# A change to a kernel

A Trainium2 kernel in raw Bass. Each change is traced through the code before it is run; then its result is given, and at the end why.

## The inputs

From the reference program:

~~~python
kernel_name = 'mk_xattn_ffn_d2_seqx_r8_2cc354'
~~~

The reference program's inputs, by name, type and shape:

~~~text
x: float32 [2, 512, 128]
ctx_1024: float32 [2, 77, 128]
L0_xattn_Wq: float32 [128, 128]
L0_xattn_bq: float32 [128]
L0_xattn_Wk: float32 [128, 128]
L0_xattn_bk: float32 [128]
L0_xattn_Wv: float32 [128, 128]
L0_xattn_bv: float32 [128]
L0_xattn_scale: float32 [1, 1, 128]
L0_ffn_Wr: float32 [8, 128]
L0_ffn_W1: float32 [8, 512, 128]
L0_ffn_W2: float32 [8, 128, 256]
L1_xattn_Wq: float32 [128, 128]
L1_xattn_Wkv: float32 [128, 256]
L1_ffn_W1: float32 [512, 128]
L1_ffn_b1: float32 [512]
L1_ffn_W2: float32 [128, 512]
L1_ffn_b2: float32 [128]
~~~

## The kernel

This version passes the check below. Parts that the changes do not touch are left out, as marked.

~~~python
import concourse.bass as bass
from concourse import mybir
from contextlib import ExitStack
import numpy as np
P = 128
B, N_TOK, C = 2, 512, 128
CTX = 77
HEADS = 16
HEAD_DIM = C // HEADS
EXPERTS, FFN = 8, 256
TILES = N_TOK // P
CHUNKS_PER_EXPERT = FFN // P
CHUNKS = EXPERTS * CHUNKS_PER_EXPERT
FF1 = 4 * C
# ... lines 15 to 20 stand in the diff
PACK = {}
_at = 0
for _name, _width in (("ctxT", B * CTX), ("Wkv0", 2 * C), ("Wq0", C), ("scale_bq", 2), ("ident", C),
                      ("Wkv1", 2 * C), ("Wq1T", C), ("WrT", EXPERTS), ("b1", FF1_CHUNKS), ("b2", 1),
                      ("kv_mask", KV_COLS), ("iota", EXPERTS)):
    PACK[_name] = (_at, _at + _width)
    _at += _width
PACK_COLS = _at
ROW_COLS = 2 * 2 * C + C
def build(nc, x, pack, rows, w1, w2, ternary_w, out):
# ... lines 31 to 33 left out
    with ctx:
        def sb(name, shape, dt=f32):
            return ctx.enter_context(nc.sbuf_tensor(name, shape, dt))
        def sem(name):
            return ctx.enter_context(nc.semaphore(name))
        def bank(name):
            return ctx.enter_context(nc.psum_tensor(name, [P, 512], f32))
        def per_half(name, shape, dt=f32):
            return [sb(f"{name}_{h}", shape, dt) for h in range(B)]
        small = sb("small", [P, PACK_COLS])
        row_sb = sb("row_sb", [1, ROW_COLS])
        w1_raw = sb("w1_raw", [P, RAW, 2 * FFN])
        w2_raw = sb("w2_raw", [P, RAW, CHUNKS_PER_EXPERT, C])
        tw_raw = sb("tw_raw", [P, 2, FF1])
        x_in = per_half("x_in", [P, TILES, C])
        def packed(name):
            a, b = PACK[name]
            return small[:, a:b]
        ctxT, ident = packed("ctxT"), packed("ident")
        w1_hi = sb("w1_hi", [P, EXPERTS, 2 * FFN], f32r)
        w1_lo = sb("w1_lo", [P, EXPERTS, 2 * FFN], f32r)
# ... lines 55 to 59 left out
        ones = sb("ones", [P, P])
# ... lines 61 to 96 left out
        xn1T = per_half("xn1T", [P, N_TOK])
        q_relu = [sb("q_relu", [P, N_TOK])] * B
        q_act = [sb("q_act", [P, N_TOK])] * B
        q_sq = per_half("q_sq", [P, N_TOK])
        q_cube = per_half("q_cube", [P, N_TOK])
        q_six = per_half("q_six", [P, N_TOK])
        q_rec = per_half("q_rec", [P, TILES])
        q_ratio = per_half("q_ratio", [P, TILES])
        q_inv = per_half("q_inv", [P, TILES])
# ... lines 106 to 113 stand in the diff
        top8_at = per_half("top8_at", [P, TILES, 8], u32)
        gap = per_half("gap", [P, TILES])
        gap_tanh = per_half("gap_tanh", [P, TILES])
        top_w = per_half("top_w", [P, 2, TILES])
        pick = per_half("pick", [P, 2, TILES, EXPERTS])
        pick_w = per_half("pick_w", [P, 2, TILES, EXPERTS])
        route = per_half("route", [P, TILES, EXPERTS])
        route_hl = per_half("route_hl", [P, TILES, 2 * EXPERTS], f32r)
        routeT = per_half("routeT", [2 * EXPERTS, N_TOK], f32r)
        moeT = [sb("moeT", [P, N_TOK])] * B
        x2 = per_half("x2", [P, TILES, C])
        xn3T = [sb("xn3T", [P, N_TOK])] * B
        s_max = per_half("s_max", [P, TILES])
        s_shift = [sb("s_shift", [P, TILES, CTX])] * B
        s_exp = per_half("s_exp", [P, TILES, CTX])
        s_sum = per_half("s_sum", [P, TILES])
        s_inv = per_half("s_inv", [P, TILES])
        probsT = [sb("probsT", [CTX, N_TOK])] * B
        x3 = x1
        xn4_hi = per_half("xn4_hi", [P, N_TOK], f32r)
        xn4_lo = per_half("xn4_lo", [P, N_TOK], f32r)
        yT = q_six
        SG, SW, AB, HL = 3, 3, 3, 4
        silu_g = [sb(f"silu_g_{i}", [P, N_TOK]) for i in range(SG)]
        gated = [sb(f"gated_{i}", [P, N_TOK]) for i in range(SW)]
        hid = [sb(f"hid_{i}", [P, N_TOK]) for i in range(AB)]
        hid_hi = [sb(f"hid_hi_{i}", [P, N_TOK], f32r) for i in range(HL)]
        hid_lo = [sb(f"hid_lo_{i}", [P, N_TOK], f32r) for i in range(HL)]
        route_b = [sb(f"route_b_{i}", [P, N_TOK]) for i in range(2)]
        gelu = [q_relu[0], q_act[0], q_sq[0], q_sq[1]]
        gelu_hi, gelu_lo = hid_hi, hid_lo
        gate_ps = [bank("gate_ps_0"), bank("gate_ps_1")]
        val_ps = [bank("val_ps_0"), bank("val_ps_1")]
        acc_ps = bank("acc_ps")
# ... lines 148 to 153 stand in the diff
        small_in, rows_in, tw_in = sem("small_in"), sem("rows_in"), sem("tw_in")
        x_loaded = [sem(f"x_loaded_{h}") for h in range(B)]
        w1_in = [sem(f"w1_in_{e}") for e in range(EXPERTS)]
        w2_in = [sem(f"w2_in_{e}") for e in range(EXPERTS)]
        ones_set, powers_set, v_ones_set = sem("ones_set"), sem("powers_set"), sem("v_ones_set")
        scale_row_ps, scale_read = sem("scale_row_ps"), sem("scale_read")
        sp_ln_ready, sp_ready = sem("sp_ln_ready"), sem("sp_ready")
        kv_ps_ready, kv_read = sem("kv_ps_ready"), sem("kv_read")
        k_div_ready, k_sq_ready, k_cube_ready, k_six_ready = (
            sem("k_div_ready"), sem("k_sq_ready"), sem("k_cube_ready"), sem("k_six_ready"))
        k_ratio_ready, k_factor_ready, k_feat_ready = (
            sem("k_ratio_ready"), sem("k_factor_ready"), sem("k_feat_ready"))
        kvh_ps_ready, kvh_ready = sem("kvh_ps_ready"), sem("kvh_ready")
        k1T_ps_ready, k1T_ready = sem("k1T_ps_ready"), sem("k1T_ready")
        wqk_ps_ready, wqk_ready = sem("wqk_ps_ready"), sem("wqk_ready")
        v1_ps_ready, v1_ready = sem("v1_ps_ready"), sem("v1_ready")
        abs_ready, abs_ps_ready, tern_ready, select_ready = (
            sem("abs_ready"), sem("abs_ps_ready"), sem("tern_ready"), sem("select_ready"))
        w_hi_ready, w_lo_ready = sem("w_hi_ready"), sem("w_lo_ready")
        var_ready, rstd_ready, ln_ready, lnT_ps_ready = (
            [sem(f"{name}_{i}") for i in LN] for name in ("var_ready", "rstd_ready", "ln_ready", "lnT_ps_ready"))
        xn1T_ready, q_ps_ready, q_relu_ready, q_act_ready = (
            sem("xn1T_ready"), sem("q_ps_ready"), sem("q_relu_ready"), sem("q_act_ready"))
        q_sq_ready, q_cube_ready, q_six_ready = (
# ... lines 178 to 184 stand in the diff
            sem("route_ready"), sem("routeT_ps_ready"), sem("routeT_ready"))
        spread_ready, route_b_ready = sem("spread_ready"), sem("route_b_ready")
        gate_ready, val_ready = sem("gate_ready"), sem("val_ready")
        silu_ready, gated_ready, hid_ready = sem("silu_ready"), sem("gated_ready"), sem("hid_ready")
        hid_hi_ready, hid_lo_ready, w2_done = sem("hid_hi_ready"), sem("hid_lo_ready"), sem("w2_done")
        acc_ready, moeT_ready, moe_ps_ready, x2_ready = (
            sem("acc_ready"), sem("moeT_ready"), sem("moe_ps_ready"), sem("x2_ready"))
        xn3T_ready, score_ps_ready, s_shift_ready, s_exp_ready = (
            sem("xn3T_ready"), sem("score_ps_ready"), sem("s_shift_ready"), sem("s_exp_ready"))
        probsT_ps_ready, probsT_ready = sem("probsT_ps_ready"), sem("probsT_ready")
        att1_ps_ready, x3_ready = sem("att1_ps_ready"), sem("x3_ready")
        xn4_hi_ready, xn4_lo_ready = sem("xn4_hi_ready"), sem("xn4_lo_ready")
        ff_ps_ready, gelu_ready, gelu_hi_ready, gelu_lo_ready = (
            sem("ff_ps_ready"), sem("gelu_ready"), sem("gelu_hi_ready"), sem("gelu_lo_ready"))
        y_ps_ready, y_ready, y_stored = sem("y_ps_ready"), sem("y_ready"), sem("y_stored")
        dve_chain, act_chain, pool_chain = sem("dve_chain"), sem("act_chain"), sem("pool_chain")
        def ln_index(layer, h, which):
            return 4 * layer + 2 * h + which
        block = ctx.enter_context(nc.Block())
        @block.sync
        def _(sp_q):
            sp_q.dma_start(x_in[0][:, :, :], x[0].rearrange("(p t) c -> p t c", t=TILES)).then_inc(x_loaded[0], 16)
            sp_q.dma_start(row_sb[:, :], rows).then_inc(rows_in, 16)
            sp_q.dma_start(small[:, :], pack).then_inc(small_in, 16)
            sp_q.dma_start(x_in[1][:, :, :], x[1].rearrange("(p t) c -> p t c", t=TILES)).then_inc(x_loaded[1], 16)
            for e in range(EXPERTS):
# ... lines 211 to 216 left out
            for h in range(B):
                sp_q.wait_ge(y_ready, h + 1)
                sp_q.dma_start(out[:, h, :], yT[h][:, :]).then_inc(y_stored, 16)
            sp_q.wait_ge(y_stored, 16 * B)
        @block.gpsimd
        def _(pool):
            nc.gpsimd.memset(ones[:, :], 1.0).then_inc(ones_set, 1)
# ... lines 224 to 233 left out
                nc.gpsimd.tensor_tensor(k_factor[:, :], k_ratio[:, :], half_power[0:CTX, 0:B],
                                        ALU.pow).then_inc(k_factor_ready, 1)
            def q_root(h):
# ... lines 237 to 246 stand in the diff
                pool.wait_ge(gated_ready, n + 1)
                pool.wait_ge(route_b_ready, n // CHUNKS_PER_EXPERT + 1)
                if n >= AB:
                    pool.wait_ge(hid_lo_ready, n - AB + 1)
                nc.gpsimd.tensor_tensor(hid[n % AB][:, :], gated[n % SW][:, :],
                                        route_b[(n // CHUNKS_PER_EXPERT) % 2][:, :],
                                        ALU.mult).then_inc(hid_ready, 1)
            def ff_round(h, c):
                k = FF1_CHUNKS * h + c
                pool.wait_ge(gelu_ready, k + 1)
                if h:
                    pool.wait_ge(y_ps_ready, h)
                else:
# ... lines 260 to 281 stand in the diff
            for c in range(FF1_CHUNKS):
                ff_round(0, c)
            rstd(ln_index(1, 1, 1))
            for c in range(FF1_CHUNKS):
                ff_round(1, c)
        @block.scalar
        def _(act):
            def w_hi(e):
                act.wait_ge(w1_in[e], 16)
                nc.scalar.activation(w1_hi[:, e, :], w1_raw[:, e % RAW, :], ACT.Copy).then_inc(w_hi_ready, 1)
                act.wait_ge(w2_in[e], 16)
                nc.scalar.activation(w2_hi[:, e, :, :], w2_raw[:, e % RAW, :, :], ACT.Copy).then_inc(w_hi_ready, 1)
            def softplus():
                act.wait_ge(scale_row_ps, 1)
                nc.scalar.activation(sp_in[:, 0:C], gate_ps[1][:, 0:C], ACT.Copy).then_inc(act_chain, 1)
                act.wait_ge(small_in, 16)
                a, _b = PACK["scale_bq"]
                nc.scalar.activation(sp_in[:, C:C + 1], small[:, a:a + 1], ACT.Copy).then_inc(scale_read, 1)
# ... lines 300 to 305 left out
                nc.scalar.activation(sp_ln[:, :], sp_exp[:, :], ACT.Ln, bias=1.0).then_inc(sp_ln_ready, 1)
            def k_squares(src, dst, ready, row, done):
                act.wait_ge(ready, 1)
                for b in range(B):
                    nc.scalar.activation(dst[:, b, :], src[:, b, :], ACT.Square,
                                         accum_out=k_sums[:, row, b:b + 1]).then_inc(done, 1)
            def ctx1_reads():
                act.wait_ge(k1T_ps_ready, 1)
                nc.scalar.activation(k1T[:, :], val_ps[0][:, 0:B * CTX], ACT.Copy).then_inc(k1T_ready, 1)
                act.wait_ge(v1_ps_ready, 1)
                nc.scalar.activation(v1[:, :, :], val_ps[1][0:CTX, 0:B * C].rearrange("p (b c) -> p b c", b=B),
                                     ACT.Copy).then_inc(v1_ready, 1)
            def wqk_read():
                act.wait_ge(wqk_ps_ready, 1)
                nc.scalar.activation(wq_k1T[:, :], val_ps[0][:, 0:B * CTX], ACT.Copy).then_inc(wqk_ready, 1)
# ... lines 321 to 327 left out
            def copy_T(dst, src, i, done):
                act.wait_ge(lnT_ps_ready[i], 1)
                nc.scalar.activation(dst[:, :], src[:, :], ACT.Copy).then_inc(done, 1)
            def q_first(h):
                act.wait_ge(q_ps_ready, h + 1)
                act.wait_ge(sp_ready, 1)
                nc.scalar.activation(q_relu[h][:, :], q_ps[h][:, :], ACT.Relu, bias=bq_inv_sp[:, :],
                                     scale=inv_sp[:, C:C + 1]).then_inc(q_relu_ready, 1)
            def q_square(h):
                act.wait_ge(q_act_ready, h + 1)
                nc.scalar.activation(q_sq[h][:, :], q_act[h][:, :], ACT.Square).then_inc(q_sq_ready, 1)
# ... lines 339 to 344 stand in the diff
            def silu(n):
                act.wait_ge(gate_ready, n + 1)
                if n >= SG:
                    act.wait_ge(gated_ready, n - SG + 1)
                nc.scalar.activation(silu_g[n % SG][:, :], gate_ps[n % 2][:, :], ACT.Silu).then_inc(silu_ready, 1)
            def read_spread(g):
                act.wait_ge(spread_ready, g + 1)
                if g >= 2:
                    act.wait_ge(hid_ready, CHUNKS_PER_EXPERT * (g - 1))
                nc.scalar.activation(route_b[g % 2][:, :], spread_ps[:, :], ACT.Copy).then_inc(route_b_ready, 1)
            def hid_round(n):
# ... lines 356 to 358 left out
                nc.scalar.activation(hid_hi[n % HL][:, :], hid[n % AB][:, :], ACT.Copy).then_inc(hid_hi_ready, 1)
            def read_acc(h):
                act.wait_ge(acc_ready, h + 1)
                nc.scalar.activation(moeT[h][:, :], acc_ps[:, :], ACT.Copy).then_inc(moeT_ready, 1)
            def softmax_exp(h):
                act.wait_ge(s_shift_ready, h + 1)
                nc.scalar.activation(s_exp[h][:, :, :], s_shift[h][:, :, :], ACT.Exp,
                                     scale=float(1.0 / np.sqrt(C))).then_inc(s_exp_ready, 1)
            def read_probsT(h):
                act.wait_ge(probsT_ps_ready, h + 1)
                nc.scalar.activation(probsT[h][:, :], side1[0:CTX, :], ACT.Copy).then_inc(probsT_ready, 1)
            def ff_gelu(h, c):
                k = FF1_CHUNKS * h + c
                act.wait_ge(ff_ps_ready, k + 1)
                if h:
                    act.wait_ge(gelu_lo_ready, k - FF1_CHUNKS + 1)
                a, _b = PACK["b1"]
                nc.scalar.activation(gelu[c][:, :], ff_ps[c][:, :], ACT.Gelu,
                                     bias=small[:, a + c:a + c + 1]).then_inc(gelu_ready, 1)
# ... lines 378 to 431 stand in the diff
            softmax_exp(1)
            for c in range(FF1_CHUNKS):
                ff_gelu(0, c)
            read_probsT(1)
            finish(0)
            copy_T(xn4_hi[1], acc_ps, ln_index(1, 1, 1), xn4_hi_ready)
            for c in range(FF1_CHUNKS):
# ... lines 439 to 441 left out
        def _(dve):
# ... lines 443 to 447 left out
            def ln_begin(src, i):
                for t in range(TILES):
                    last = nc.vector.bn_stats(ln_stats[i][:, t, :], src[:, t, :])
                link(last)
                for t in range(TILES):
                    last = nc.vector.bn_aggr(ln_mv[i][:, t, :], ln_stats[i][:, t, :])
                link(last)
                nc.vector.tensor_scalar(ln_var[i][:, :], ln_mv[i][:, :, 1], LN_EPS, None, ALU.add).then_inc(var_ready[i], 1)
            def ln_end(src, i):
                dve.wait_ge(rstd_ready[i], 1)
                for t in range(TILES):
                    nc.vector.tensor_scalar(ln_out[i][:, t, :], src[:, t, :], ln_mv[i][:, t, 0:1],
                                            ln_rstd[i][:, t:t + 1], ALU.subtract, ALU.mult).then_inc(ln_ready[i], 1)
            def softplus_end():
# ... lines 462 to 467 left out
                nc.vector.tensor_tensor(bq_inv_sp[:, :], inv_sp[:, C:C + 1], small[:, a + 1:b], ALU.mult).then_inc(sp_ready, 1)
# ... lines 469 to 494 left out
            def select_round():
                nc.vector.tensor_tensor(select[:, :, :],
                                        ident[0:2 * EXPERTS, 0:EXPERTS].unsqueeze(2).broadcast_to([2 * EXPERTS, EXPERTS, P]),
                                        ident[0:2 * EXPERTS, EXPERTS:2 * EXPERTS].unsqueeze(2).broadcast_to([2 * EXPERTS, EXPERTS, P]),
# ... lines 499 to 505 left out
            def att0_begin(h):
                dve.wait_ge(att0_ps_ready, h + 1)
                link(nc.vector.reciprocal(q_rec[h][:, :], side0[:, 0:TILES]))
                nc.vector.tensor_tensor(q_ratio[h][:, :], side0[:, TILES:2 * TILES], q_rec[h][:, :],
                                        ALU.mult).then_inc(q_ratio_ready, 1)
            def att0_end(h):
                dve.wait_ge(q_inv_ready, h + 1)
                link(nc.vector.tensor_scalar(q_inv_eps[h][:, :], q_inv[h][:, :], FOCUS_EPS, None, ALU.mult))
                for i, ps in enumerate((side0[:, P:P + 2 * KV_COLS], side1[:, 0:2 * KV_COLS])):
                    nd = ps.rearrange("p (t c) -> p t c", t=2)
# ... lines 516 to 520 left out
                for i, ps in enumerate((side0[:, P:P + 2 * KV_COLS], side1[:, 0:2 * KV_COLS])):
                    nd = ps.rearrange("p (t c) -> p t c", t=2)[:, :, 0:C]
                    last = nc.vector.tensor_tensor(
                        att0[h][:, 2 * i:2 * i + 2, :].rearrange("p t (g d) -> p t g d", g=HEADS),
                        nd.rearrange("p t (g d) -> p t g d", g=HEADS),
                        inv_den[h][:, 2 * i:2 * i + 2, :].unsqueeze(3).broadcast_to([P, 2, HEADS, HEAD_DIM]),
                        ALU.mult)
                last.then_inc(att0_read, 1)
# ... lines 529 to 536 stand in the diff
                lg = side1[:, 0:TILES * EXPERTS].rearrange("p (t e) -> p t e", t=TILES)
                for t in range(TILES):
                    last = nc.vector.max(top8[h][:, t, :], lg[:, t, :])
# ... lines 540 to 544 left out
            def route_weights(h):
# ... lines 546 to 549 left out
                for k in range(2):
                    last = nc.vector.tensor_tensor(pick[h][:, k, :, :],
                                                   packed("iota").unsqueeze(1).broadcast_to([P, TILES, EXPERTS]),
                                                   top8_at[h][:, :, k:k + 1].broadcast_to([P, TILES, EXPERTS]),
                                                   ALU.is_equal)
                link(last)
                for k in range(2):
                    last = nc.vector.tensor_tensor(pick_w[h][:, k, :, :], pick[h][:, k, :, :],
                                                   top_w[h][:, k, :].unsqueeze(2).broadcast_to([P, TILES, EXPERTS]),
# ... lines 559 to 561 left out
                link(nc.vector.tensor_copy(route_hl[h][:, :, 0:EXPERTS], route[h][:, :, :]))
                nc.vector.tensor_tensor(route_hl[h][:, :, EXPERTS:2 * EXPERTS], route[h][:, :, :],
                                        route_hl[h][:, :, 0:EXPERTS].bitcast(f32), ALU.subtract).then_inc(route_ready, 1)
            def route_T(h):
                dve.wait_ge(routeT_ps_ready, h + 1)
                nc.vector.tensor_copy(routeT[h][:, :], side1[0:2 * EXPERTS, :]).then_inc(routeT_ready, 1)
            def hidden(n):
                dve.wait_ge(val_ready, n + 1)
# ... lines 570 to 572 left out
                nc.vector.tensor_tensor(gated[n % SW][:, :], val_ps[n % 2][:, :], silu_g[n % SG][:, :],
                                        ALU.mult).then_inc(gated_ready, 1)
# ... lines 575 to 591 left out
            def add_moe(h):
                dve.wait_ge(moe_ps_ready, h + 1)
                nc.vector.tensor_tensor(x2[h][:, :, :], layer1_ps[h][:, :].rearrange("p (t c) -> p t c", t=TILES),
                                        x1[h][:, :, :], ALU.add).then_inc(x2_ready, 1)
# ... lines 596 to 602 left out
            def softmax_sum(h):
                dve.wait_ge(s_exp_ready, h + 1)
                link(nc.vector.tensor_reduce(s_sum[h][:, :], s_exp[h][:, :, :], AX.X, ALU.add))
                link(nc.vector.reciprocal(s_inv[h][:, :], s_sum[h][:, :]))
            def add_att1(h):
                dve.wait_ge(att1_ps_ready, h + 1)
                for t in range(TILES):
                    nc.vector.scalar_tensor_tensor(out=x3[h][:, t, :], in0=layer1_ps[h][:, t * P:(t + 1) * P],
                                                   scalar=s_inv[h][:, t:t + 1], in1=x2[h][:, t, :],
                                                   op0=ALU.mult, op1=ALU.add).then_inc(x3_ready, 1)
                dve.wait_ge(x3_ready, TILES * (h + 1))
            def xn4_rest(h):
                dve.wait_ge(xn4_hi_ready, h + 1)
                nc.vector.tensor_tensor(xn4_lo[h][:, :], layer1_ps[h][:, :], xn4_hi[h][:, :].bitcast(f32),
                                        ALU.subtract).then_inc(xn4_lo_ready, 1)
            def ff_rest(h, c):
                k = FF1_CHUNKS * h + c
                dve.wait_ge(gelu_hi_ready, k + 1)
                nc.vector.tensor_tensor(gelu_lo[c][:, :], gelu[c][:, :], gelu_hi[c][:, :].bitcast(f32),
                                        ALU.subtract).then_inc(gelu_lo_ready, 1)
# ... lines 623 to 631 left out
            ln_begin(x_in[1], ln_index(0, 1, 0))
# ... lines 633 to 635 left out
            ln_end(x_in[1], ln_index(0, 1, 0))
# ... lines 637 to 641 left out
            ln_begin(x1[0], ln_index(0, 0, 1))
            select_round()
            ln_end(x1[0], ln_index(0, 0, 1))
            xn2_rest(0)
            for n in range(B * CHUNKS):
# ... lines 647 to 656 left out
                if n == 4:
                    att0_end(1)
                    ln_begin(x1[1], ln_index(0, 1, 1))
                if n == 5:
# ... lines 661 to 704 stand in the diff
                ff_rest(1, c)
        @block.tensor
        def _(pe):
            def ln_T(dst, i):
                for t in range(TILES):
# ... lines 710 to 715 stand in the diff
                nc.tensor.matmul(gate_ps[1][:, 0:C], ones[0:1, :], row_sb[:, 4 * C:5 * C],
                                 start=True, stop=True).then_inc(scale_row_ps, 1)
                nc.tensor.matmul(gate_ps[0][0:CTX, :], ones[0:1, 0:CTX], row_sb[:, 0:4 * C], start=True, stop=False)
            def ctx0_keys_values():
                a, b = PACK["Wkv0"]
                pe.wait_ge(small_in, 16)
                for i in range(B):
                    last = nc.tensor.matmul(gate_ps[0][0:CTX, i * 2 * C:(i + 1) * 2 * C], ctxT[:, i * CTX:(i + 1) * CTX],
                                            small[:, a:b], start=False, stop=(i == B - 1))
                last.then_inc(kv_ps_ready, 1)
            def ctx1_keys_values():
                a, _b = PACK["Wkv1"]
                nc.tensor.matmul(val_ps[0][:, 0:B * CTX], small[:, a:a + C], ctxT, start=True, stop=True).then_inc(k1T_ps_ready, 1)
                for i in range(B):
                    last = nc.tensor.matmul(val_ps[1][0:CTX, i * C:(i + 1) * C], ctxT[:, i * CTX:(i + 1) * CTX],
                                            small[:, a + C:a + 2 * C], start=True, stop=True)
                last.then_inc(v1_ps_ready, 1)
            def ctx1_wq_keys():
                pe.wait_ge(k1T_ready, 1)
                nc.tensor.matmul(val_ps[0][:, 0:B * CTX], packed("Wq1T"), k1T[:, :], start=True, stop=True).then_inc(wqk_ps_ready, 1)
            def head_sums():
# ... lines 737 to 739 left out
                for i in range(B):
                    last = nc.tensor.matmul(acc_ps[:, i * KV_COLS:(i + 1) * KV_COLS], k_feat[:, i, :], v_ones[:, i, :],
                                            start=True, stop=True)
                last.then_inc(kvh_ps_ready, 1)
            def q_project(h):
# ... lines 745 to 748 left out
                nc.tensor.matmul(q_ps[h][:, :], packed("Wq0"), xn1T[h][:, :], start=True, stop=True).then_inc(q_ps_ready, 1)
            def att0_products(h):
                pe.wait_ge(kvh_ready, 1)
# ... lines 752 to 758 stand in the diff
                for t in range(TILES):
                    ps = side0[:, P + t * KV_COLS:P + (t + 1) * KV_COLS] if t < 2 else side1[:, (t - 2) * KV_COLS:(t - 1) * KV_COLS]
                    nc.tensor.matmul(ps, q_cube[h][:, t * P:(t + 1) * P], kv_heads[:, h, :], start=True, stop=True)
                pe.wait_ge(q_sq_ready, h + 1)
                for t in range(TILES):
                    nc.tensor.matmul(side0[:, t:t + 1], q_sq[h][:, t * P:(t + 1) * P], ones[:, 0:1], start=True, stop=True)
                pe.wait_ge(q_six_ready, h + 1)
                for t in range(TILES):
                    last = nc.tensor.matmul(side0[:, TILES + t:TILES + t + 1], q_six[h][:, t * P:(t + 1) * P], ones[:, 0:1],
# ... lines 768 to 780 stand in the diff
                pe.wait_ge(logits_read, h + 1)
                for t in range(TILES):
                    last = nc.tensor.transpose(side1[0:2 * EXPERTS, t * P:(t + 1) * P],
                                               route_hl[h][:, t, :].bitcast(f32), ident)
                last.then_inc(routeT_ps_ready, 1)
            def spread(g):
                h, e = divmod(g, EXPERTS)
                pe.wait_ge(routeT_ready, h + 1)
                pe.wait_ge(select_ready, 1)
# ... lines 790 to 801 stand in the diff
                pe.wait_ge(xn2_hi_ready, h + 1)
                if h == 0:
                    pe.wait_ge(w_lo_ready, 2 * e + 2)
                if n == 0:
                    pe.wait_ge(kv_read, 1)
                    pe.wait_ge(wqk_ready, 1)
                if n == 1:
                    pe.wait_ge(q_relu_ready, 2)
# ... lines 810 to 819 stand in the diff
                if m == 0:
                    pe.wait_ge(kvh_ready, 1)
                if j == 0 and h:
                    pe.wait_ge(moeT_ready, h)
                pe.wait_ge(hid_lo_ready, m + 1)
                hi, lo = hid_hi[m % HL][:, :], hid_lo[m % HL][:, :]
                nc.tensor.matmul(acc_ps[:, :], w2_lo[:, e, c, :], hi, start=(j == 0), stop=False)
                nc.tensor.matmul(acc_ps[:, :], w2_hi[:, e, c, :], lo, start=False, stop=False)
                nc.tensor.matmul(acc_ps[:, :], w2_hi[:, e, c, :], hi, start=False, stop=(j == CHUNKS - 1)).then_inc(w2_done, 1)
                if j == CHUNKS - 1:
                    pe.wait_ge(w2_done, m + 1)
# ... lines 831 to 837 stand in the diff
                if h == 0:
                    pe.wait_ge(tern_ready, 1)
                for t in range(TILES):
                    last = nc.tensor.transpose(layer1_ps[h][:, t * P:(t + 1) * P], moeT[h][:, t * P:(t + 1) * P], ident)
                last.then_inc(moe_ps_ready, 1)
            def scores(h):
                pe.wait_ge(xn3T_ready, h + 1)
                pe.wait_ge(x2_ready, h + 1)
                pe.wait_ge(wqk_ready, 1)
                for t in range(TILES):
                    last = nc.tensor.matmul(layer1_ps[h][:, t * CTX:(t + 1) * CTX], xn3T[h][:, t * P:(t + 1) * P],
                                            wq_k1T[:, h * CTX:(h + 1) * CTX], start=True, stop=True)
                last.then_inc(score_ps_ready, 1)
            def probs_turn(h):
                pe.wait_ge(s_exp_ready, h + 1)
                for t in range(TILES):
                    last = nc.tensor.transpose(side1[0:CTX, t * P:(t + 1) * P], s_exp[h][:, t, :], ident)
                last.then_inc(probsT_ps_ready, 1)
            def att1_products(h):
                pe.wait_ge(probsT_ready, h + 1)
                for t in range(TILES):
                    last = nc.tensor.matmul(layer1_ps[h][:, t * C:(t + 1) * C], probsT[h][:, t * P:(t + 1) * P], v1[:, h, :],
                                            start=True, stop=True)
                last.then_inc(att1_ps_ready, 1)
            def residual_T(h):
                pe.wait_ge(x3_ready, TILES * (h + 1))
# ... lines 864 to 872 stand in the diff
                pe.wait_ge(tern_ready, 2)
                if h == 0:
                    pe.wait_ge(silu_ready, B * CHUNKS)
                    if c >= 2:
                        pe.wait_ge(gated_ready, B * CHUNKS)
                else:
                    pe.wait_ge(gelu_ready, c + 1)
                w = tern[:, 0, c * P:(c + 1) * P]
                nc.tensor.matmul(ff_ps[c][:, :], w, xn4_lo[h][:, :], start=True, stop=False)
                nc.tensor.matmul(ff_ps[c][:, :], w, xn4_hi[h][:, :], start=False, stop=True).then_inc(ff_ps_ready, 1)
# ... lines 883 to 905 stand in the diff
                    router(0)
                if n == 1:
                    route_turn(0)
                    spread(0)
                if n % CHUNKS_PER_EXPERT == 1 and n + 1 < B * CHUNKS:
                    spread(n // CHUNKS_PER_EXPERT + 1)
                if n >= W2_LAG:
                    chunk_down(n - W2_LAG)
                if n == 2:
                    att0_products(1)
# ... lines 916 to 926 stand in the diff
                if n == 23:
                    pe.wait_ge(routeT_ready, 2)
# ... lines 929 to 951 stand in the diff
                ff_up(1, c)
            for c in range(FF1_CHUNKS):
                ff_down(1, c)
def kernel(x, ctx_1024, L0_xattn_Wq, L0_xattn_bq, L0_xattn_Wk, L0_xattn_bk, L0_xattn_Wv, L0_xattn_bv,
# ... lines 956 to 966 left out
    iota = np.tile(np.arange(EXPERTS, dtype=f), (P, 1))
    parts = {
        "ctxT": ctx_.reshape(B * CTX, C).T, "Wkv0": np.concatenate([wk0, wv0], 1), "Wq0": wq0,
        "scale_bq": np.stack([scale.reshape(C), bq], 1), "ident": np.eye(C, dtype=f), "Wkv1": wkv1, "Wq1T": wq1.T,
        "WrT": wr.T, "b1": b1.reshape(FF1_CHUNKS, P).T, "b2": b2.reshape(C, 1), "kv_mask": kv_mask, "iota": iota,
    }
    arrays = {
# ... lines 974 to 977 left out
        "w2": np.ascontiguousarray(w2.reshape(EXPERTS, C, CHUNKS_PER_EXPERT, P).transpose(3, 0, 2, 1)),
        "ternary_w": np.ascontiguousarray(np.stack([tw1.T, tw2.reshape(C, FF1_CHUNKS, P).transpose(2, 1, 0).reshape(P, FF1)], 1)),
# ... lines 980 to 987 left out
~~~

## The check

Each version is built for the chip and then run in the instruction-level simulator with its race detector on. The run must end, and the outputs must be finite and agree with the reference within bounds. A version can fail by a data race, a semaphore race, a deadlock, NaN or inf, wrong values, a read of memory that it has not written, or a refusal by the build. The simulator fills memory that was never written with NaN and refuses most reads of bytes that still belong to an earlier tile.

## Change 1, to the kernel above

~~~diff
--- before.py
+++ after.py
@@ -15,6 +15,7 @@
 FF1_CHUNKS = FF1 // P
 KV_COLS = C + HEADS
 W2_LAG = 3
+WARM = [12, 8, 8, 20, 4]
 RAW = 4
 FOCUS_EPS = 1e-6
 LN_EPS = 1e-5
@@ -106,8 +107,9 @@
         q_inv_eps = per_half("q_inv_eps", [P, TILES])
         den = per_half("den", [P, TILES, HEADS])
         inv_den = per_half("inv_den", [P, TILES, HEADS])
-        x1 = per_half("x1", [P, TILES, C])
-        att0 = x1
+        att0 = [sb("att0", [P, TILES, C])] * B
+        x1 = x_in
+        xn2T = sb("xn2T", [P, N_TOK])
         xn2_hi = per_half("xn2_hi", [P, N_TOK], f32r)
         xn2_lo = per_half("xn2_lo", [P, N_TOK], f32r)
         top8 = per_half("top8", [P, TILES, 8])
@@ -148,6 +150,7 @@
         spread_ps = bank("spread_ps")
         side0 = bank("side0")
         side1 = bank("side1")
+        y_ps = [spread_ps, side0]
         layer1_ps = [side0, acc_ps]
         q_ps = [side1, gate_ps[1]]
         ff_ps = [gate_ps[0], gate_ps[1], val_ps[0], val_ps[1]]
@@ -178,7 +181,7 @@
             sem("q_sq_ready"), sem("q_cube_ready"), sem("q_six_ready"))
         att0_ps_ready, q_ratio_ready, q_inv_ready, att0_read = (
             sem("att0_ps_ready"), sem("q_ratio_ready"), sem("q_inv_ready"), sem("att0_read"))
-        xn2_hi_ready, xn2_lo_ready = sem("xn2_hi_ready"), sem("xn2_lo_ready")
+        xn2_hi_ready, xn2T_ready, xn2_lo_ready = sem("xn2_hi_ready"), sem("xn2T_ready"), sem("xn2_lo_ready")
         logits_ready, logits_read, gap_ready, gap_tanh_ready = (
             sem("logits_ready"), sem("logits_read"), sem("gap_ready"), sem("gap_tanh_ready"))
         route_ready, routeT_ps_ready, routeT_ready = (
@@ -237,10 +240,12 @@
                 pool.wait_ge(q_ratio_ready, h + 1)
                 nc.gpsimd.tensor_tensor(q_inv[h][:, :], q_ratio[h][:, :], half_power[:, 0:TILES],
                                         ALU.pow).then_inc(q_inv_ready, 1)
-            def w_lo(e):
-                pool.wait_ge(w_hi_ready, 2 * e + 2)
+            def w1_rest(e):
+                pool.wait_ge(w_hi_ready, 2 * e + 1)
                 nc.gpsimd.tensor_tensor(w1_lo[:, e, :], w1_raw[:, e % RAW, :], w1_hi[:, e, :].bitcast(f32),
                                         ALU.subtract).then_inc(w_lo_ready, 1)
+            def w2_rest(e):
+                pool.wait_ge(w_hi_ready, 2 * e + 2)
                 nc.gpsimd.tensor_tensor(w2_lo[:, e, :, :], w2_raw[:, e % RAW, :, :], w2_hi[:, e, :, :].bitcast(f32),
                                         ALU.subtract).then_inc(w_lo_ready, 1)
             def weigh(n):
@@ -260,22 +265,29 @@
                     pool.wait_ge(w2_done, B * CHUNKS - HL + c + 1)
                 nc.gpsimd.tensor_scalar(gelu_hi[c][:, :], gelu[c][:, :], 1.0, 0.0, ALU.mult, ALU.add).then_inc(gelu_hi_ready, 1)
             rstd(ln_index(0, 0, 0))
+            for e in range(2):
+                w1_rest(e)
+                w2_rest(e)
             k_root()
             rstd(ln_index(0, 1, 0))
-            w_lo(0)
+            for e in range(2, 4):
+                w1_rest(e)
+                w2_rest(e)
             q_root(0)
-            w_lo(1)
+            for e in range(4, 6):
+                w1_rest(e)
+                w2_rest(e)
             rstd(ln_index(0, 0, 1))
-            w_lo(2)
+            for e in range(6, 8):
+                w1_rest(e)
+                w2_rest(e)
             for n in range(B * CHUNKS):
                 weigh(n)
-                if n % 2 == 0 and n < 10:
-                    w_lo(3 + n // 2)
                 if n == 1:
                     q_root(1)
                 if n == 4:
                     rstd(ln_index(0, 1, 1))
-                if n == 20:
+                if n == 21:
                     rstd(ln_index(1, 0, 0))
             rstd(ln_index(1, 0, 1))
             rstd(ln_index(1, 1, 0))
@@ -339,6 +351,12 @@
             def q_sixth(h):
                 act.wait_ge(q_cube_ready, h + 1)
                 nc.scalar.activation(q_six[h][:, :], q_cube[h][:, :], ACT.Square).then_inc(q_six_ready, 1)
+            def xn2_columns(h):
+                copy_T(xn2_hi[h], side0, ln_index(0, h, 1), xn2_hi_ready)
+                if h:
+                    act.wait_ge(xn2_lo_ready, h)
+                    act.wait_ge(logits_ready, h)
+                nc.scalar.activation(xn2T[:, :], side0[:, :], ACT.Copy).then_inc(xn2T_ready, 1)
             def route_tanh(h):
                 act.wait_ge(gap_ready, h + 1)
                 nc.scalar.activation(gap_tanh[h][:, :], gap[h][:, :], ACT.Tanh, scale=0.5).then_inc(gap_tanh_ready, 1)
@@ -378,54 +396,54 @@
             def finish(h):
                 act.wait_ge(y_ps_ready, h + 1)
                 a, b = PACK["b2"]
-                nc.scalar.activation(yT[h][:, :], spread_ps[:, :], ACT.Identity, bias=small[:, a:b]).then_inc(y_ready, 1)
+                nc.scalar.activation(yT[h][:, :], y_ps[h][:, :], ACT.Identity, bias=small[:, a:b]).then_inc(y_ready, 1)
             nc.scalar.preload_act_table_set("natural_log_exp_and_others")
             softplus()
+            w_hi(0)
             copy_T(xn1T[0], side0, ln_index(0, 0, 0), xn1T_ready)
+            w_hi(1)
             k_squares(k_div, k_sq, k_div_ready, 0, k_sq_ready)
             q_first(0)
             q_square(0)
             k_squares(k_cube, k_six, k_cube_ready, 1, k_six_ready)
-            w_hi(0)
+            w_hi(2)
             q_sixth(0)
             copy_T(xn1T[1], spread_ps, ln_index(0, 1, 0), xn1T_ready)
             ctx1_reads()
-            w_hi(1)
-            w_hi(2)
+            w_hi(3)
             q_first(1)
             q_square(1)
+            w_hi(4)
             q_sixth(1)
             wqk_read()
-            copy_T(xn2_hi[0], side0, ln_index(0, 0, 1), xn2_hi_ready)
+            w_hi(5)
+            w_hi(6)
+            xn2_columns(0)
+            w_hi(7)
             for n in range(B * CHUNKS):
                 silu(n)
                 if n == 0:
                     route_tanh(0)
-                    w_hi(3)
                 if n % CHUNKS_PER_EXPERT == 0 and n:
                     read_spread(n // CHUNKS_PER_EXPERT)
                 if n == 1:
                     read_spread(0)
-                if n in (2, 4, 6, 8):
-                    w_hi(3 + n // 2)
                 if n >= 2:
                     hid_round(n - 2)
                 if n == 7:
-                    copy_T(xn2_hi[1], side0, ln_index(0, 1, 1), xn2_hi_ready)
-                if n == 9:
+                    xn2_columns(1)
+                if n == 11:
                     route_tanh(1)
-                if n == 11:
+                if n == 12:
                     abs_sums()
                 if n == 19:
                     read_acc(0)
                 if n == 24:
                     copy_T(xn3T[0], side1, ln_index(1, 0, 0), xn3T_ready)
-                if n == 27:
-                    softmax_exp(0)
-                if n == 29:
-                    read_probsT(0)
             hid_round(B * CHUNKS - 2)
+            softmax_exp(0)
             hid_round(B * CHUNKS - 1)
+            read_probsT(0)
             read_acc(1)
             copy_T(xn4_hi[0], side0, ln_index(1, 0, 1), xn4_hi_ready)
             copy_T(xn3T[1], side1, ln_index(1, 1, 0), xn3T_ready)
@@ -529,8 +547,8 @@
                 dve.wait_ge(att0_read, h + 1)
                 link(nc.vector.tensor_tensor(x1[h][:, :, :], x_in[h][:, :, :], att0[h][:, :, :], ALU.add))
             def xn2_rest(h):
-                dve.wait_ge(xn2_hi_ready, h + 1)
-                nc.vector.tensor_tensor(xn2_lo[h][:, :], side0[:, :], xn2_hi[h][:, :].bitcast(f32),
+                dve.wait_ge(xn2T_ready, h + 1)
+                nc.vector.tensor_tensor(xn2_lo[h][:, :], xn2T[:, :], xn2_hi[h][:, :].bitcast(f32),
                                         ALU.subtract).then_inc(xn2_lo_ready, 1)
             def route_top(h):
                 dve.wait_ge(logits_ready, h + 1)
@@ -661,44 +679,42 @@
                     ln_end(x1[1], ln_index(0, 1, 1))
                 if n == 8:
                     xn2_rest(1)
-                if n == 9:
+                if n == 10:
                     route_top(1)
-                if n == 10:
+                if n == 11:
                     route_weights(1)
-                if n == 12:
+                if n == 13:
                     route_T(1)
-                if n == 13:
+                if n == 14:
                     thresholds()
                     ternary(0)
-                if n == 14:
+                if n == 15:
                     ternary(1)
                 if n == 20:
                     add_moe(0)
                     ln_begin(x2[0], ln_index(1, 0, 0))
-                if n == 21:
+                if n == 22:
                     ln_end(x2[0], ln_index(1, 0, 0))
                 if n == 26:
                     softmax_shift(0)
-                if n == 28:
-                    softmax_sum(0)
-                if n == 31:
-                    add_att1(0)
-                    ln_begin(x3[0], ln_index(1, 0, 1))
             hidden_rest(B * CHUNKS - 2)
             hidden_rest(B * CHUNKS - 1)
-            ln_end(x3[0], ln_index(1, 0, 1))
+            softmax_sum(0)
+            add_att1(0)
+            ln_begin(x3[0], ln_index(1, 0, 1))
             add_moe(1)
             ln_begin(x2[1], ln_index(1, 1, 0))
+            ln_end(x3[0], ln_index(1, 0, 1))
+            ln_end(x2[1], ln_index(1, 1, 0))
             xn4_rest(0)
-            ln_end(x2[1], ln_index(1, 1, 0))
             softmax_shift(1)
+            softmax_sum(1)
             for c in range(2):
-                ff_rest(0, c)
-            softmax_sum(1)
-            for c in range(2, FF1_CHUNKS):
                 ff_rest(0, c)
             add_att1(1)
             ln_begin(x3[1], ln_index(1, 1, 1))
+            for c in range(2, FF1_CHUNKS):
+                ff_rest(0, c)
             ln_end(x3[1], ln_index(1, 1, 1))
             xn4_rest(1)
             for c in range(FF1_CHUNKS):
@@ -710,6 +726,9 @@
                     pe.wait_ge(ln_ready[i], t + 1)
                     last = nc.tensor.transpose(dst[:, t * P:(t + 1) * P], ln_out[i][:, t, :], ident)
                 last.then_inc(lnT_ps_ready[i], 1)
+            def keep_warm(ps, passes):
+                for _ in range(passes):
+                    nc.tensor.matmul(ps[:, 0:P], ones[:, :], ones[:, :], start=True, stop=True)
             def bias_rows():
                 pe.wait_ge(ones_set, 1)
                 pe.wait_ge(rows_in, 16)
@@ -752,7 +771,7 @@
                 pe.wait_ge(q_cube_ready, h + 1)
                 if h:
                     pe.wait_ge(routeT_ready, h)
-                    pe.wait_ge(xn2_lo_ready, h)
+                    pe.wait_ge(xn2T_ready, h)
                 else:
                     pe.wait_ge(q_relu_ready, 1)
                     pe.wait_ge(xn1T_ready, 1)
@@ -768,13 +787,11 @@
                                             start=True, stop=True)
                 last.then_inc(att0_ps_ready, 1)
             def router(h):
-                pe.wait_ge(xn2_lo_ready, h + 1)
+                pe.wait_ge(xn2T_ready, h + 1)
                 pe.wait_ge(att0_read, h + 1)
                 for t in range(TILES):
-                    for part in (xn2_lo, xn2_hi):
-                        last = nc.tensor.matmul(side1[:, t * EXPERTS:(t + 1) * EXPERTS],
-                                                part[h][:, t * P:(t + 1) * P].bitcast(f32), packed("WrT"),
-                                                start=(part is xn2_lo), stop=(part is xn2_hi))
+                    last = nc.tensor.matmul(side1[:, t * EXPERTS:(t + 1) * EXPERTS], xn2T[:, t * P:(t + 1) * P],
+                                            packed("WrT"), start=True, stop=True)
                 last.then_inc(logits_ready, 1)
             def route_turn(h):
                 pe.wait_ge(route_ready, h + 1)
@@ -790,12 +807,17 @@
                 if g:
                     pe.wait_ge(route_b_ready, g)
                 nc.tensor.matmul(spread_ps[:, :], select[:, e, :], routeT[h][:, :], start=True, stop=True).then_inc(spread_ready, 1)
-            def up(ps, h, e, col, done):
-                hi, lo = w1_hi[:, e, col:col + P], w1_lo[:, e, col:col + P]
-                nc.tensor.matmul(ps, lo, xn2_hi[h][:, :], start=True, stop=False)
-                nc.tensor.matmul(ps, hi, xn2_hi[h][:, :], start=False, stop=False)
-                pe.wait_ge(xn2_lo_ready, h + 1)
-                nc.tensor.matmul(ps, hi, xn2_lo[h][:, :], start=False, stop=True).then_inc(done, 1)
+            def up(n, h, e):
+                c = n % CHUNKS_PER_EXPERT
+                gate, val = gate_ps[n % 2][:, :], val_ps[n % 2][:, :]
+                for ps, col, done in ((gate, FFN + c * P, gate_ready), (val, c * P, val_ready)):
+                    hi, lo = w1_hi[:, e, col:col + P], w1_lo[:, e, col:col + P]
+                    if ps is val and n >= 2:
+                        pe.wait_ge(gated_ready, n - 1)
+                    nc.tensor.matmul(ps, lo, xn2_hi[h][:, :], start=True, stop=False)
+                    nc.tensor.matmul(ps, hi, xn2_hi[h][:, :], start=False, stop=False)
+                    pe.wait_ge(xn2_lo_ready, h + 1)
+                    nc.tensor.matmul(ps, hi, xn2_lo[h][:, :], start=False, stop=True).then_inc(done, 1)
             def chunk_up(n):
                 h, j = divmod(n, CHUNKS)
                 e, c = divmod(j, CHUNKS_PER_EXPERT)
@@ -810,10 +832,7 @@
                     pe.wait_ge(v1_ready, 1)
                 if n >= 2:
                     pe.wait_ge(silu_ready, n - 1)
-                up(gate_ps[n % 2][:, :], h, e, FFN + c * P, gate_ready)
-                if n >= 2:
-                    pe.wait_ge(gated_ready, n - 1)
-                up(val_ps[n % 2][:, :], h, e, c * P, val_ready)
+                up(n, h, e)
             def chunk_down(m):
                 h, j = divmod(m, CHUNKS)
                 e, c = divmod(j, CHUNKS_PER_EXPERT)
@@ -831,7 +850,7 @@
                     pe.sem_inc(acc_ready, 1)
             def ternary_sum():
                 pe.wait_ge(abs_ready, 2)
-                pe.wait_ge(xn2_lo_ready, B)
+                pe.wait_ge(xn2T_ready, B)
                 nc.tensor.matmul(side0[:, 0:2], ones[:, :], abs_sum[:, :], start=True, stop=True).then_inc(abs_ps_ready, 1)
             def moe_turn(h):
                 pe.wait_ge(moeT_ready, h + 1)
@@ -864,9 +883,9 @@
                 if h == 0:
                     pe.wait_ge(route_b_ready, B * EXPERTS)
                 else:
-                    pe.wait_ge(y_ready, h)
-                for t in range(TILES):
-                    nc.tensor.matmul(spread_ps[:, t * P:(t + 1) * P], x3[h][:, t, :], ident, start=(t == 0), stop=False,
+                    pe.wait_ge(xn4_lo_ready, h)
+                for t in range(TILES):
+                    nc.tensor.matmul(y_ps[h][:, t * P:(t + 1) * P], x3[h][:, t, :], ident, start=(t == 0), stop=False,
                                      skip_group_check=True)
             def ff_up(h, c):
                 pe.wait_ge(xn4_lo_ready, h + 1)
@@ -883,23 +902,30 @@
             def ff_down(h, c):
                 pe.wait_ge(gelu_lo_ready, FF1_CHUNKS * h + c + 1)
                 w = tern[:, 1, c * P:(c + 1) * P]
-                nc.tensor.matmul(spread_ps[:, :], w, gelu_lo[c][:, :], start=False, stop=False, skip_group_check=True)
-                last = nc.tensor.matmul(spread_ps[:, :], w, gelu_hi[c][:, :], start=False, stop=(c == FF1_CHUNKS - 1),
+                nc.tensor.matmul(y_ps[h][:, :], w, gelu_lo[c][:, :], start=False, stop=False, skip_group_check=True)
+                last = nc.tensor.matmul(y_ps[h][:, :], w, gelu_hi[c][:, :], start=False, stop=(c == FF1_CHUNKS - 1),
                                         skip_group_check=True)
                 if c == FF1_CHUNKS - 1:
                     last.then_inc(y_ps_ready, 1)
+            pe.wait_ge(ones_set, 1)
+            keep_warm(acc_ps, WARM[0])
             bias_rows()
             ctx0_keys_values()
             ln_T(side0, ln_index(0, 0, 0))
+            ctx1_keys_values()
             q_project(0)
-            ctx1_keys_values()
+            keep_warm(acc_ps, WARM[1])
             ln_T(spread_ps, ln_index(0, 1, 0))
             head_sums()
             q_project(1)
             ctx1_wq_keys()
+            pe.wait_ge(v1_ready, 1)
+            keep_warm(val_ps[1], WARM[2])
             att0_products(0)
+            keep_warm(val_ps[1], WARM[3])
             pe.wait_ge(att0_read, 1)
             ln_T(side0, ln_index(0, 0, 1))
+            keep_warm(val_ps[1], WARM[4])
             for n in range(B * CHUNKS):
                 chunk_up(n)
                 if n == 0:
@@ -916,11 +942,11 @@
                 if n == 6:
                     pe.wait_ge(att0_read, 2)
                     ln_T(side0, ln_index(0, 1, 1))
-                if n == 8:
+                if n == 9:
                     router(1)
-                if n == 11:
+                if n == 12:
                     route_turn(1)
-                if n == 12:
+                if n == 13:
                     ternary_sum()
                 if n == 19:
                     moe_turn(0)
@@ -929,23 +955,23 @@
                     ln_T(side1, ln_index(1, 0, 0))
                 if n == 25:
                     scores(0)
-                if n == 28:
-                    probs_turn(0)
-                if n == 30:
-                    att1_products(0)
-            for m in range(B * CHUNKS - W2_LAG, B * CHUNKS):
-                chunk_down(m)
+            chunk_down(B * CHUNKS - 3)
+            chunk_down(B * CHUNKS - 2)
+            probs_turn(0)
+            chunk_down(B * CHUNKS - 1)
+            att1_products(0)
             moe_turn(1)
             residual_T(0)
             ln_T(side0, ln_index(1, 0, 1))
+            pe.wait_ge(probsT_ready, 1)
+            ln_T(side1, ln_index(1, 1, 0))
+            scores(1)
             for c in range(FF1_CHUNKS):
                 ff_up(0, c)
-            ln_T(side1, ln_index(1, 1, 0))
-            scores(1)
             probs_turn(1)
+            att1_products(1)
             for c in range(FF1_CHUNKS):
                 ff_down(0, c)
-            att1_products(1)
             residual_T(1)
             ln_T(acc_ps, ln_index(1, 1, 1))
             for c in range(FF1_CHUNKS):
~~~

### Trace

1. The diff in order.
 - `WARM` constants are added.
 - `att0` becomes one buffer shared by both halves, `x1 = x_in`, and `xn2T` is a new single buffer.
 - `y_ps = [spread_ps, side0]`; semaphore `xn2T_ready` is added.
 - Pool: `w_lo` splits into `w1_rest`/`w2_rest`, all issued before the chunk loop; `rstd(ln_index(1, 0, 0))` moves from 20 to 21.
 - Scalar: `xn2_columns`, `finish` reads `y_ps[h]`, `w_hi` is moved forward, and the layer-1 steps of half 0 move to the tail.
 - Vector: `xn2_rest` reads `xn2T`; routing, ternary and tail orders shift.
 - Tensor: `keep_warm`, one-pass `router`, `up` rewritten, `residual_T`/`ff_down` use `y_ps[h]`, and the prologue, loop and tail are reordered.

2. Space and operands. The old `x1` took 2 x 2048 bytes per partition; `att0` and `xn2T` take 2048 each, so the total is unchanged. `keep_warm` multiplies `ones` [128,128] into 128 fp32 columns of one bank. `router` takes fp32 `xn2T` and `WrT`, K = 128, into 8 columns. Both are legal shapes.

3. In-place `x1`. `x1[h] = x_in[h] + att0[h]` runs on Vector after `att0_read`. Earlier readers of `x_in[h]` are `ln_begin`/`ln_end`, also on Vector. For half 1, `ln_end(x_in[1])` stands in the prologue, while `att0_end(1)` and its add come in the loop at n == 4. The normalised values pass through Tensor and Scalar before `att0_ps_ready` reaches 2, so those reads are ordered before the write.

4. Shared `att0`. Does half 1 overwrite it before half 0's add has read it? The add is wrapped in `link(...)`, on the same engine, long before `att0_end(1)`. The reuse is ordered.

5. Shared `xn2T`. Scalar writes it for h = 0 after `lnT_ps_ready`, with count 1. Readers are `router(0)` (gives `logits_ready` 1) and `xn2_rest(0)` (gives `xn2_lo_ready` 1). Before the h = 1 write stand `wait_ge(xn2_lo_ready, 1)` and `wait_ge(logits_ready, 1)`. Both reads are covered. Both increments come from before n = 7: `xn2_rest(0)` is before the Vector loop and `router(0)` is at n = 0.

6. `side0` after the weaker wait. `att0_products(1)` and `ternary_sum` now wait for `xn2T_ready` 1 and 2. The two side0 reads in `xn2_columns` are both Scalar, the second carrying the increment; the Trainium skill's TensorE page gives Scalar a strict FIFO queue. Vector no longer reads the bank there. No reader remains when Tensor writes.

7. Warm-up banks. The first 12 passes write `acc_ps` after `ones_set`, and 8 more follow before `head_sums` writes that bank; no engine reads it before `kvh_ps_ready`. The 8, 20 and 4 passes on `val_ps[1]` come after `wait_ge(v1_ready, 1)`, when Scalar's read of the context values has finished. `chunk_up(1)` later starts a new group there. TensorE matmuls complete in program order, so the writes do not cross.

8. Do the early weight steps form a cycle? Pool entries 0 and 1 need `w_hi_ready` up to 4; Scalar gives these after `copy_T(xn1T[0])`, whose `rstd` is first on Pool. `k_root` follows; Scalar's two `k_squares` precede `w_hi(2)`. `rstd(ln_index(0, 1, 0))` precedes Pool entries 2 and 3, and Scalar needs it before `w_hi(3)`. `q_root(0)` needs `w_hi(3)` first, which depends only on `xn1T[1]` and the context matmuls, all before `att0_products(0)` on Tensor.
 Entries 4 and 5 need counts 10 and 12. `w_hi(5)` stands after `q_sixth(1)`. Is half 1's cube on Vector after something waiting for Pool's later `rstd(ln_index(0, 0, 1))`? That part is left out and untouched, but the old Scalar queue also did `q_sixth(1)` before `xn2_hi[0]`, which `xn2_rest(0)` needs. The lines printed from `ln_begin(x1[0])` to `xn2_rest(0)` hold no cube, so it stands before them. `w_hi(5)` and `w_hi(6)` precede `xn2_columns(0)`, and `rstd(ln_index(0, 0, 1))` does not wait for `w_hi(6)`. Entries 6 and 7 follow without a loop.

9. Raw slots. Expert 4 reuses slot 0. The reload waits are in lines left out; `w_lo_ready` still counts two per expert in order. `w1_rest(e)` at `2 * e + 1` needs just `w1_hi`, produced first. Reload of 4 to 7 depends at most on Pool entries 0 to 3, all before the matching `w_hi(4)` to `w_hi(7)` are needed.

10. Mid-loop. Tensor n = 9 issues `router(1)`, Vector n = 10 takes `route_top(1)`, and Scalar n = 11 the tanh. Vector n = 11 forms the weights, Tensor n = 12 transposes, and Vector n = 13 gives `routeT_ready` 2. `spread(8)` comes at n = 15. `abs_sums` at 12, `ternary_sum` at 13 and `thresholds` at 14 are in order. Pool's `rstd` after `weigh(21)` needs `hid_lo_ready` 19 and `gated_ready` 22, available before Vector's `ln_end` at 22.

11. `up`: the identity test `ps is val` picks the second tuple entry; n = 2 waits for `gated_ready` 1, and n = 31 for 30, as the removed line did. Writes to gate banks keep `silu_ready` n - 1.

12. Tail, half 0. Tensor runs `chunk_down(29)`, `chunk_down(30)`, `probs_turn(0)`, `chunk_down(31)`. Scalar runs `hid_round(30)`, exp, `hid_round(31)`, `read_probsT(0)`, and Vector finishes both rests first. Vector's `add_att1(0)` then gets `att1_ps_ready` 1. `ln_T(side1, ...)` for half 1 is guarded by `wait_ge(probsT_ready, 1)`.

13. Tail, half 1. `softmax_shift(1)` reuses `s_shift` after `softmax_sum(0)` waited for exp 0. `scores(1)` precedes `ff_up(0, c)`, so Vector's `softmax_sum(1)` before `ff_rest(0, 0)` is fed. `read_probsT(1)` follows four gelus, which need no Vector result from this half-step. `att1_products(1)` feeds `add_att1(1)`, after which rests 2 and 3 release `ff_down(0, c)` and `finish(0)`. The chain advances.

14. `y_ps[1] = side0`. `residual_T(1)` waits for `xn4_lo_ready` 1, which Vector posts after reading side0 and after Scalar's `xn4_hi` copy. Between the t = 0 start and the last `ff_down(1, c)`, Tensor writes only `acc_ps` and the ff banks, so accumulation bits survive. The Trainium skill's PSUM page says a start clears bits over the bank; the later slices then overwrite, and `ff_down` adds. `spread_ps` for half 0 is likewise left alone.

15. Weighing: no step found an unordered access, a cycle or a changed value. The riskiest new access is the second write of the single `xn2T`, closed by the `xn2_lo_ready` and `logits_ready` waits. What stays open is only the omitted reload and Vector prologue lines, which are untouched. The forecast is a pass.

Verdict before the run: it passes the check (chance of passing: 88 in 100).

### Result

The version passed the check.

## Why change 1 passed

A near version failed with a data race:

~~~text
PsumBankConflict: PSUM bank conflict (core 0): PE WRITE(val_ps_1) and the earlier Activation READ(val_ps_1) both use PSUM bank 3, partitions 0-31, and nothing orders them: the earlier instruction is Activation instruction #22 and engine PE is only synchronized with Activation instructions through #21.
Prior Instruction I-338 : ACT Activation wait:S[v1_ps_ready]>=1 out=[dt.float32@v1_set:[[256, 77], [1, 256]]] in=[dt.float32@val_ps_1_set:[[512, 77], [1, 256]], 0, 1, 0] func=ActivationFunctionType.Copy  update:S[v1_ready]++1
[cut]
~~~

From that version to this one:

~~~diff
--- before.py
+++ after.py
@@ -727,7 +727,7 @@
                     last = nc.tensor.transpose(dst[:, t * P:(t + 1) * P], ln_out[i][:, t, :], ident)
                 last.then_inc(lnT_ps_ready[i], 1)
-            def keep_warm(passes):
+            def keep_warm(ps, passes):
                 for _ in range(passes):
-                    nc.tensor.matmul(val_ps[1][:, 256:384], ones[:, :], ones[:, :], start=True, stop=True)
+                    nc.tensor.matmul(ps[:, 0:P], ones[:, :], ones[:, :], start=True, stop=True)
             def bias_rows():
                 pe.wait_ge(ones_set, 1)
@@ -909,5 +909,5 @@
                     last.then_inc(y_ps_ready, 1)
             pe.wait_ge(ones_set, 1)
-            keep_warm(WARM[0])
+            keep_warm(acc_ps, WARM[0])
             bias_rows()
             ctx0_keys_values()
@@ -915,15 +915,16 @@
             ctx1_keys_values()
             q_project(0)
-            keep_warm(WARM[1])
+            keep_warm(acc_ps, WARM[1])
             ln_T(spread_ps, ln_index(0, 1, 0))
             head_sums()
             q_project(1)
             ctx1_wq_keys()
-            keep_warm(WARM[2])
+            pe.wait_ge(v1_ready, 1)
+            keep_warm(val_ps[1], WARM[2])
             att0_products(0)
-            keep_warm(WARM[3])
+            keep_warm(val_ps[1], WARM[3])
             pe.wait_ge(att0_read, 1)
             ln_T(side0, ln_index(0, 0, 1))
-            keep_warm(WARM[4])
+            keep_warm(val_ps[1], WARM[4])
             for n in range(B * CHUNKS):
                 chunk_up(n)
~~~

The easiest place to break was the warm-up traffic, which adds TensorE writes to shared PSUM banks. `ctx1_reads` has Scalar copy `val_ps[1][0:CTX, 0:B * C]` into `v1` and post `v1_ready`. In this version `pe.wait_ge(v1_ready, 1)` stands before `keep_warm(val_ps[1], WARM[2])`, and the two earlier calls write `acc_ps`, which nothing printed reads until `kvh_ps_ready`.

The near version wrote `val_ps[1][:, 256:384]` at every call, without that wait. Scalar read columns 0 to 255, so no bytes overlapped, but the bank did. The message names Activation #22, the `v1` copy, with PE synchronized only through #21. The write is likely that of `WARM[2]`: `ctx1_wq_keys` had just waited for `k1T_ready`, the copy directly before.

The deciding rule is bank times 32-partition quadrant, not address. The message applies it, and the Trainium skill's PSUM page states it as a hardware error, even for disjoint columns. Chip behaviour of the near version: not run.

The trace in hindsight. The forecast was right. Step 7 decided it: it names `v1_ready` and the finished Scalar read. It omits that separate columns would not have helped. Step 15 ranks `xn2T` as riskiest instead; its waits do hold.

Step 8 is false in "Scalar gives these after `copy_T(xn1T[0])`": `w_hi(0)` stands before that copy and gives counts 1 and 2; only `w_hi(1)`, counts 3 and 4, follows it. Its claim that `w_hi(3)` depends only on `xn1T[1]` and the context matmuls is also too narrow: on Scalar `w_hi(3)` stands behind `k_squares(k_cube, ...)` and `q_sixth(0)`, which wait for `k_cube_ready` and `q_cube_ready`, and it waits for `w1_in[3]` and `w2_in[3]` itself. No cycle results. Step 1 overstates the Scalar move: only `softmax_exp(0)` and `read_probsT(0)` go to the tail, while `copy_T(xn3T[0], ...)` stays at n == 24.

Step 9 rests on the left-out reload waits, and step 8 on left-out Vector prologue lines. The pass settles both doubts for the simulator, as well as the tail order of steps 12 and 13 and the `side0` accumulation of step 14.

To carry over. When dummy matmuls are added to keep TensorE busy, check each call site for a Scalar or Vector access to the same PSUM bank and quadrant that no semaphore orders with it; choosing unused columns of the bank gives no protection.
